# A change to a kernel

A Trainium2 kernel in raw Bass. Each change is traced through the code before it is run; then its result is given, and at the end why.

## The inputs

From the reference program:

~~~python
kernel_name = 'mk_prb_d1_jaxref_r8_d39e0a'
_drawn_inputs = setup_inputs
def setup_inputs(seed: int=0):
    np.random.seed(seed)
    _w = jnp.asarray
    def _L0_attn_setup():
        import jax, jax.numpy as jnp
        import numpy as np
        NUM_BUCKETS = 63
        def _rp_bucket(N):
            rel = jnp.arange(N)[None, :] - jnp.arange(N)[:, None]
            half = NUM_BUCKETS // 2
            return (jnp.clip(rel, -half, half) + half).astype(jnp.int32)
        key = jax.random.key(seed)
        ks = jax.random.split(key, 7)
        B, N, C, H = (4, 128, 128, 16)
        hd = C // H
        g = lambda k, shp, sc: jax.random.normal(k, shp, jnp.float32) * sc
        return {'x': g(ks[0], (B, N, C), 1.0), 'w_qkv': g(ks[1], (3 * C, C), C ** (-0.5)), 'w_proj': g(ks[2], (C, C), C ** (-0.5)), 'b_proj': jnp.zeros((C,), jnp.float32), 'rpe_q_table': g(ks[3], (H, hd, NUM_BUCKETS), 0.02), 'rpe_k_table': g(ks[4], (H, hd, NUM_BUCKETS), 0.02), 'rpe_v_table': g(ks[5], (H, NUM_BUCKETS, hd), 0.02)}
    _L0_attn_in = _L0_attn_setup()
    def _L0_ffn_setup():
        import jax, jax.numpy as jnp
        import numpy as np
        E = 64
        K = 6
        CAP = 64
        ROUTE_SCALE = 1.0
        key = jax.random.key(seed)
        ks = jax.random.split(key, 9)
        B, S, D, I = (2, 128, 128, 88)
        SI = 2 * I
        s = 0.02
        return {'x': jax.random.normal(ks[0], (B, S, D), jnp.float32), 'gate_w': jax.random.normal(ks[1], (E, D), jnp.float32) * s, 'gate_b': jnp.zeros((E,), jnp.float32), 'w1': jax.random.normal(ks[2], (E, I, D), jnp.float32) * s, 'w2': jax.random.normal(ks[3], (E, D, I), jnp.float32) * s, 'w3': jax.random.normal(ks[4], (E, I, D), jnp.float32) * s, 'ws1': jax.random.normal(ks[5], (SI, D), jnp.float32) * s, 'ws2': jax.random.normal(ks[6], (D, SI), jnp.float32) * s, 'ws3': jax.random.normal(ks[7], (SI, D), jnp.float32) * s}
    _L0_ffn_in = _L0_ffn_setup()
    _d = {'L0_attn_x': _L0_attn_in['x'], 'L0_attn_w_qkv': _L0_attn_in['w_qkv'], 'L0_attn_w_proj': _L0_attn_in['w_proj'], 'L0_attn_b_proj': _L0_attn_in['b_proj'], 'L0_attn_rpe_q_table': _L0_attn_in['rpe_q_table'], 'L0_attn_rpe_k_table': _L0_attn_in['rpe_k_table'], 'L0_attn_rpe_v_table': _L0_attn_in['rpe_v_table'], 'L0_ffn_gate_w': _L0_ffn_in['gate_w'], 'L0_ffn_gate_b': _L0_ffn_in['gate_b'], 'L0_ffn_w1': _L0_ffn_in['w1'], 'L0_ffn_w2': _L0_ffn_in['w2'], 'L0_ffn_w3': _L0_ffn_in['w3'], 'L0_ffn_ws1': _L0_ffn_in['ws1'], 'L0_ffn_ws2': _L0_ffn_in['ws2'], 'L0_ffn_ws3': _L0_ffn_in['ws3']}
    _x0 = _d['L0_attn_x']
    _d['L0_attn_x'] = jax.random.normal(jax.random.fold_in(jax.random.key(seed), 1), (4, 1024, 128), dtype=_x0.dtype)
    del _x0
    return _d
def setup_inputs(seed=0):
    import zlib
    import numpy as np
    out = dict(_drawn_inputs(seed))
    spreads = {'L0_attn_b_proj': (0.0, 0.367), 'L0_ffn_gate_b': (0.0, 0.8)}
    factors = {'L0_attn_rpe_q_table': 39.96,
     'L0_attn_rpe_k_table': 64.0,
     'L0_attn_rpe_v_table': 16.493,
     'L0_ffn_gate_w': 8.0,
     'L0_ffn_w1': 8.0,
     'L0_ffn_w2': 8.0,
     'L0_ffn_w3': 8.0,
     'L0_ffn_ws1': 8.0,
     'L0_ffn_ws2': 8.0,
     'L0_ffn_ws3': 8.0}
    for name, (base, spread) in spreads.items():
        noise = np.random.default_rng([zlib.crc32(name.encode()), seed]).standard_normal(out[name].shape)
        drawn = base * np.exp(spread * noise) if base else spread * noise
        out[name] = jnp.asarray(drawn.astype(out[name].dtype))
    for name, factor in factors.items():
        out[name] = (out[name] * factor).astype(out[name].dtype)
    return out
~~~

## The kernel

This version passes the check below. Parts that the changes do not touch are left out, as marked.

~~~python
import concourse.bass as bass
from concourse import mybir
from contextlib import ExitStack
class Sig:
    def __init__(self, sem):
        self.sem = sem
        self.n = 0
class Line:
    def __init__(self):
        self.q = []
        self.seen = {}
    def do(self, f, sig=None, by=1):
# ... lines 13 to 18 left out
    def dma(self, sig, out, in_):
        return self.do(lambda e: e.dma_start(out, in_), sig, 16)
    def wait(self, sig, n=None):
        n = sig.n if n is None else n
        if n and n > self.seen.get(id(sig), 0):
            self.seen[id(sig)] = n
            self.q.append(lambda e: e.wait_ge(sig.sem, n))
    def after(self, *tokens):
        for t in tokens:
            if t is not None:
                self.wait(*t)
# ... lines 30 to 32 left out
class Area:
    def __init__(self, arena, start, cols):
        self.arena, self.at, self.end = arena, start, start + cols
    def carve(self, cols, dt=mybir.dt.float32):
        n = (cols + 1) // 2 if dt is mybir.dt.bfloat16 else cols
        n = (n + 7) // 8 * 8
        v = self.arena[:, self.at:self.at + n]
        self.at += n
        assert self.at <= self.end, (self.at, self.end)
        return (v if dt is mybir.dt.float32 else v.bitcast(dt))[:, 0:cols]
    def area(self, cols):
        a = Area(self.arena, self.at, cols)
        self.at += cols
        assert self.at <= self.end, (self.at, self.end)
        return a
def fused_block(nc, x, w_qkvT, w_qk, w_projT, b_proj, rk, rq, rv, rvL, rvR, gate_wT, gate_b,
                w13, w2g, ws1T, ws3T, ws2T, cst, cmask, out):
    fp32 = mybir.dt.float32
# ... lines 51 to 55 left out
    T, NB, H, B = 4096, 32, 16, 4
    NU = B * H
    NT_ = 8 * NU
    LAG = 12
    MOE_AT = (16, 19, 25, 28, 29, 2, 0)
# ... lines 61 to 67 stand in the diff
    RL = 4
    OT_AT = (15, 18, 21, 24)
    VAL = (13, 17, 18)
    HD0, HD2 = 7, (9, 10, 11, 12, 13, 14)
    TD = (2, 0, 2, 1, 1, 3, 1, 1, 1, 0, 0, 2)
    DW0, DW2 = 3, (6, 8, 10)
# ... lines 74 to 86 stand in the diff
    T0d = scratch("T0d", [H, 255 * 8], fp32)
    TLd = scratch("TLd", [H, 159 * 8], fp32)
    TRd = scratch("TRd", [H, 159 * 8], fp32)
    DWd = scratch("DWd", [H, 128, 3072], fp32)
    PVd = scratch("PVd", [H, B, 128, 256], fp32)
    RSd = scratch("RSd", [H, B, 1024], fp32)
    OTd = scratch("OTd", [16, H, 8, 1024], fp32)
    OLd = scratch("OLd", [16, 1, 8, 1024], fp32)
    TX = T + 64
    XNd = scratch("XNd", [TX, 128], fp32)
    Wd = scratch("Wd", [TX * 64, 1], fp32)
    Yd = scratch("Yd", [TX, 128], fp32)
    SLd = scratch("SLd", [4096, 1], i32)
    ctx = ExitStack()
    with ctx:
        def sig(name):
            return Sig(ctx.enter_context(nc.semaphore(name)))
        arena = ctx.enter_context(nc.sbuf_tensor("arena", [128, 51 * 1024], fp32))
# ... lines 105 to 107 left out
        PE, ACTL, DVE, POOL, SP = Line(), Line(), Line(), Line(), Line()
        oPE, oACT, oDVE, oPOOL = sig("pe_done"), sig("act_done"), sig("dve_done"), sig("pool_done")
        pe = lambda f: PE.do(f, oPE)
        act = lambda f: ACTL.do(f, oACT)
        dve = lambda f: DVE.do(f, oDVE)
        pool = lambda f: POOL.do(f, oPOOL)
        ev = {}
        whole = Area(arena, 0, 51 * 1024)
        carve = whole.carve
# ... lines 117 to 122 left out
        mx = [carve(48).rearrange("p (n c) -> p n c", c=6) for _ in range(2)]
# ... lines 124 to 126 left out
        NT = carve(128, bf16)
        dump = [carve(192) for _ in range(2)]
        PVs = [carve(256) for _ in range(2)]
        Vs = carve(NB * 8)
        TK = [carve(3 * 128, bf16).rearrange("p (a n) -> p a n", a=3) for _ in range(2)]
# ... lines 132 to 136 left out
        KLR = [aKLR.carve(2048, bf16).rearrange("p (a n) -> p a n", a=2) for _ in range(3)]
        OTl = Area(arena, keep_at + 1024, 1024).carve(1024)
        QS = [aKLR.carve(T, bf16), None]
        K0 = [aKLR.carve(T + 64, bf16), None]
        NSL = 24
        aDS = whole.area(3072 + NSL * 288 + 96)
        DS = aDS.carve(3072)
        DWb = aDS.carve(NSL * 288 + 96)
        VB = [carve(2 * NB * 9).rearrange("p (a n c) -> p a n c", a=2, c=9) for _ in range(2)]
        aP = whole.area(3072)
        P = [aP.carve(1024) for _ in range(3)]
# ... lines 148 to 150 left out
        QS[1] = aR1.carve(T, bf16)
        K0[1] = aR1.carve(T + 64, bf16)
# ... lines 153 to 156 left out
        TT = [aR3.carve(192 * 8).rearrange("p (u d) -> p u d", d=8) for _ in range(2)]
# ... lines 158 to 160 left out
        XG = [aR3.carve(256).rearrange("p (a c) -> p a c", a=2) for _ in range(2)]
        XB = aR3.carve(256)
        W13 = [aR3.carve(704) for _ in range(2)]
        W2 = [aR3.carve(512).rearrange("p (e n) -> p e n", e=4) for _ in range(2)]
        EX = aR3.carve(256)
        HG = aR3.carve(256)
        YO = [aR3.carve(256).rearrange("p (a n) -> p a n", a=2) for _ in range(2)]
# ... lines 168 to 172 left out
        aR3.at = aR3.end - 128
        RC = aR3.carve(128).rearrange("p (b n) -> p b n", b=4)
        def again(a, cols):
            start = a.end - cols
            return Area(arena, start, cols)
        XT = again(aR1, 4128).carve(T)
        r2 = again(aR2, 6144)
        X = r2.carve(T).rearrange("p (n c) -> p n c", c=128)
        r0 = again(aWB, 6144)
        HT = [a.carve(1024).rearrange("p (a n) -> p a n", a=2) for a in (r2, r0)]
        ws13 = r2.carve(368)
        ws2 = r2.carve(256).rearrange("p (a n) -> p a n", a=2)
        gb = r2.carve(64)
        bp = r2.carve(128)
        n3 = aR3.end - (aR2.end)
        r3 = again(aR3, n3)
        XN = r3.carve(T).rearrange("p (n c) -> p n c", c=128)
# ... lines 190 to 201 left out
        tpad = r3.carve(6 * 127, bf16).rearrange("p (a n) -> p a n", a=6)
        r3.at = max(r3.at, again(aR3, n3).at + 2048 + 2 * NB * 66)
# ... lines 204 to 216 stand in the diff
        SB = q3.carve(NB * 66).rearrange("p (n c) -> p n c", c=66)
        Mk = q3.carve(2048, bf16).rearrange("p (n c) -> p n c", c=64)
# ... lines 219 to 233 left out
        dIn = [sig(f"dma_in{i}") for i in range(3)]
        dPc = [sig(f"dma_pieces{i}") for i in range(3)]
        dBand = sig("dma_bands_out")
        dVo, dXN, dTab = sig("dma_v_out"), sig("dma_xn_out"), sig("dma_tables_out")
        dC, dW, dInit, dY0 = sig("dma_constant_rows"), sig("dma_w_out"), sig("dma_init"), sig("dma_y_init")
# ... lines 239 to 245 left out
        def deviation(c):
            ACTL.after(ev["mv", c], tEps)
            ev["sd", c] = act(lambda e: e.activation(rstd[:, 4 * c:4 * c + 4], mv[:, 4 * c:4 * c + 4, 1], ACT.Sqrt, bias=eps))
        def norm(*tiles):
# ... lines 250 to 254 left out
            for n in tiles:
                ev["xn", c] = dve(lambda e, n=n: e.tensor_scalar(XN[:, n, :], X[:, n, :], mv[:, n, 0:1], rstd[:, n:n + 1],
                                                                 op0=ALU.subtract, op1=ALU.mult))
        def transposes(c):
            PE.after(tIdent, tPs, ev["xn", c], ev.get(("xt", c - 1)))
# ... lines 260 to 262 left out
        def transposed(c):
            ACTL.after(ev["tr", c])
            ev["xt", c] = act(lambda e: e.activation(XT[:, 512 * c:512 * c + 512], bank(0), ACT.Copy))
        bank_of = lambda k: bank((1, 2, 3, 4, 6)[k % 5])[:, 0:256 if k % 3 == 2 else 512]
        def product(k):
            c, t = divmod(k, 3)
            PE.after(ev["xt", c], ev.get(("r", k - 5)))
            o = bank_of(k)
# ... lines 271 to 280 left out
        def values(c):
            for i in range(2):
                PE.after(ev.get(("v", c - 1, i)), ev["wf"])
# ... lines 284 to 289 left out
        def values_out(c, i):
            o = bank(5 + 2 * i)[:, 0:384].rearrange("p (n c) -> p n c", c=192)
            n = slice(4 * c + 2 * i, 4 * c + 2 * i + 2)
            ACTL.after(ev["pv", c, i])
            ev["vs"] = t = act(lambda e: e.activation(VS[:, :, n, :].rearrange("p h n d -> p n h d"),
# ... lines 295 to 328 stand in the diff
            POOL.after(ev.get("xtused") if b else None)
            pool(lambda e: e.memset(K0[b][:, 0:32], 0.0))
            ev["edge", b] = pool(lambda e: e.memset(K0[b][:, 32 + T:64 + T], 0.0))
# ... lines 332 to 340 left out
        def spares_taken():
            return [(g, g.n) for _, g in spare]
        sB, sA, sAfree = sig("pe_scoresT"), sig("pe_scores"), sig("scores_read")
        sP, sPV, sWB = sig("p_ready"), sig("pe_pv"), sig("window_ready")
        sNM, sL = sig("neg_max"), sig("pe_left_edge")
        dPV = [sig(f"dma_pv{i}") for i in range(2)]
# ... lines 347 to 353 stand in the diff
        dDW = [sig(f"dma_dw{i}") for i in range(3)]
        dDWo, dOT = sig("dma_dw_out"), sig("dma_ot_out")
# ... lines 356 to 378 stand in the diff
            ev["TQ", h] = SP.dma(dTQ, TQ[0:48, 0:127], TQd[h])
            SP.after(ev.get(("B", 32 * (h - 1) - 1)), ev.get(("A", 32 * (h - 1) - 1)))
            for r, first, reps in ((0, 0, 3), (3, 1, 2), (5, 2, 1)):
                SP.dma(dQS[b], QS[b][8 * r:8 * r + 8 * reps, :], rows_of(QPd, h, first, reps, 0, c))
            SP.after(ev["const", b])
            ev["Q", h] = load_far(h, 0, dQS[b], QS[b][48:72, :], c)
        def load_k(h):
            b, c = h % 2, slice(0, T)
            k = slice(32, 32 + T)
            ev["TK", h] = SP.dma(dTK[b], TK[b][0:48, :, 0:127], TKd[h].unsqueeze(1).to_broadcast([48, 3, 127]))
            for r, first, reps in ((0, 0, 3), (3, 0, 2), (5, 0, 1)):
                SP.dma(dK0[b], K0[b][8 * r:8 * r + 8 * reps, k], rows_of(KPd, h, first, reps, 1, c))
            ev["K", h] = load_far(h, 1, dK0[b], K0[b][72:96, k], c)
# ... lines 392 to 394 left out
        def load_values(h):
            SP.after(ev.get(("VB", h - 1)), ev["vout"])
            ev["Vs", h] = SP.dma(dVs, Vs, Vd[h])
        def add_clipped(h, *sides):
            b = h % 2
            DVE.after(ev["Vs", h], ev.get(("PV", 32 * (h - 1) - 1)), ev["ones", b])
            for a in sides:
                ev["VB", h] = dve(lambda e, a=a: e.tensor_tensor(
                    VB[b][:, a, :, 0:8], Vs.rearrange("p (n d) -> p n d", d=8),
                    tvl[:, a, 8 * h:8 * h + 8].unsqueeze(1).to_broadcast([128, NB, 8]), ALU.add))
        def load_tables(h):
            b = h % 2
            SP.after(ev.get(("OTAB", h - 2)), ev["bands"], ev["wout"], ev["ranked"])
            for t, lo, n, w in ((T0d, 0, 128, 255), (TLd, 128, 32, 159), (TRd, 160, 32, 159)):
                src = bass.AP(tensor=t.tensor, offset=h * w * 8, ap=[[8, 128], [1, 8 * n]])
                ev["TT", h] = SP.dma(dTT[b], TT[b][:, lo:lo + n, :].rearrange("p u d -> p (u d)"), src)
        def load_klr(u):
            h, b = divmod(u, 4)
            s, k0 = u % 3, K0[h % 2]
# ... lines 414 to 420 stand in the diff
            SP.after(ev.get(("B", 8 * (u - 2) - 1)), ev.get(("Af", 16 * (u - 2) - 1)), ev["DWo", h], ev["zero", s])
            for g in range(4):
                v = DWb[32 * g:32 * g + 32, 8 * s * 288:(8 * s + 8) * 288].rearrange("p (n c) -> p n c", c=288)
                src = DWd[h].rearrange("(b n g) (s c) -> b g s n c", b=4, n=8, s=32)[b, g]
                ev["DW", u] = SP.dma(dDW[s], v[:, :, 96 + 32 * g:192 + 32 * g], src)
        def dw_expand(h):
            DVE.after(ev["TQ", h], ev.get(("DWq", h - 1)))
            p = TQ[0:48, 0:96].ap
            src = bass.AP(tensor=TQ.tensor, offset=TQ.offset, ap=[list(p[0])[:1] + [48], [1, 32], [1, 96]])
            ev["TQx", h] = dve(lambda e: e.tensor_copy(TQx[0:48, :, :], src))
        def dw_q(h, s0, ns):
# ... lines 432 to 434 left out
            for i in range(ns):
                s = s0 + i
                t = pe(lambda e, i=i, s=s: e.matmul(o[:, 96 * i:96 * i + 96], QS[b][0:72, s:s + 4065:32], TQx[0:72, 31 - s, :],
                                                    start=True, stop=True, skip_group_check=True))
            ev["DWq", h] = t
            ACTL.after(t, ev.get(("DWo", h - 1)))
            ACTL.do(lambda e: e.activation(DS[:, 96 * s0:96 * (s0 + ns)], o[:, 0:96 * ns], ACT.Copy), free)
            ev["DWqs", h] = spares_taken()
        def dw_k(h, k):
# ... lines 444 to 446 left out
            for i in range(16):
                c = 16 * k + i - 32
                a = 0 if c < 0 else 1 if c < 32 else 2
                t = pe(lambda e, i=i, a=a, c=c: e.matmul(
                    o[:, 32 * i:32 * i + 32], K0[b][0:96, 32 + c:32 + c + 4065:32], TK[b][0:96, a, 63 - c:95 - c],
# ... lines 452 to 464 left out
        def otab(h, c, b0=0, b1=4):
# ... lines 466 to 472 left out
            for kk in range(2):
                k = 2 * c + kk
                for part in range(2):
                    if part == 1 and not (k < 2 or k > 5):
                        continue
                    for tau in range(4):
                        oq = ob[32 * tau:32 * tau + 32, 128 * kk:128 * kk + 128]
                        p0 = 16 * k + 4 * tau
                        if part == 0:
                            u0 = 127 - p0 - 3
                            rhs = W[:, ns, 32 + p0:36 + p0].rearrange("p n q -> p q n")
                            o = oq.rearrange("p (q n) -> p q n", q=4)[:, :, ns]
                        else:
                            o4 = oq.rearrange("p (q b n) -> p q b n", q=4, b=4)
                            if k < 2:
                                u0 = 128 + 31 - p0 - 3
                                rhs = w4[:, b0:b1, 0:7, 160 + p0:164 + p0].rearrange("p b n q -> p q b n")
                                o = o4[:, :, b0:b1, 1:8]
                            else:
                                u0 = 160 + 127 - p0 - 3
# ... lines 493 to 515 left out
        def parts(ib, half):
            lo, hi = 512 * half, 512 * half + 512
            w0, w1 = max(0, 128 * ib - 32), min(1024, 128 * ib + 160)
            cut = ((False, 0, w0), (True, w0, w1), (False, w1, 1024))
            return [(w, max(a, lo), min(z, hi)) for w, a, z in cut if max(a, lo) < min(z, hi)]
        def a_half(n, half):
            u, ib = divmod(n, 8)
            h, b = divmod(u, 4)
# ... lines 524 to 526 left out
            lo, hi = 512 * half, 512 * half + 512
            PE.after(ev["Q", h], ev["K", h], ev["KLR", u], ev["const", hb], ev.get(("Af", t - 3)))
            lhs = QS[hb][0:KA, 1024 * b + 128 * ib:1024 * b + 128 * ib + 128]
            ops = []
            for kind, a, z in (("L", 0, 128 * ib), ("0", 128 * ib, 128 * ib + 128), ("R", 128 * ib + 128, 1024)):
                a, z = max(a, lo), min(z, hi)
                if a < z:
                    ops.append((a, z, K0[hb][0:KA, 32 + 1024 * b + a:32 + 1024 * b + z] if kind == "0"
                                else KLR[s][0:KA, "LR".index(kind), a:z]))
            for i, (a, z, rhs) in enumerate(ops):
                last = i == len(ops) - 1
                PE.do(lambda e, a=a, z=z, rhs=rhs, i=i, last=last: e.matmul(
                    ps[:, a - lo:z - lo], lhs, rhs, start=i == 0, stop=last, skip_group_check=True),
# ... lines 540 to 543 left out
            DVE.after(ev["A", n], ev["DW", u], ev.get(("Af", t - 2)))
            if ib == 0:
                DVE.after(ev.get(("NM", u - 2)), ev["mx"])
            c = 3 * half
            for w, a, z in parts(ib, half):
                if w:
                    ev["Af", t] = DVE.do(lambda e, a=a, z=z: e.tensor_tensor_reduce(
                        out=dump[t % 2][:, 0:z - a], in0=ps[:, a - lo:z - lo], in1=DWb[:, slot + a:slot + z],
                        scale=1.0, scalar=NEG, op0=ALU.add, op1=ALU.max, accum_out=m[:, ib, 3 * half:3 * half + 1]), sAfree)
                else:
                    c += 1
                    ev["Af", t] = DVE.do(lambda e, a=a, z=z, c=c: e.tensor_reduce(
                        out=m[:, ib, c:c + 1], in_=ps[:, a - lo:z - lo], axis=AX.X, op=ALU.max), sAfree)
# ... lines 557 to 562 left out
        def neg_max(u, read):
            m = mx[u % 2]
            def op(f, *tokens):
                def g():
                    DVE.after(ev.get(("NM", "last")), *[ev.get(t) if t[0] == "MT" else t for t in tokens])
# ... lines 568 to 571 left out
            op(lambda e: e.scalar_tensor_tensor(out=mr, in0=mm, scalar=-1.0, in1=NM[:, 0:8], op0=ALU.mult, op1=ALU.subtract))
            op(lambda e: e.tensor_copy(NM[:, 8:16], mr))
            op(lambda e: e.tensor_tensor(NM[:, 16:24], mr, NM[:, 8:16], ALU.subtract))
        def m_rows(u):
            h, b = divmod(u, 4)
            PE.after(ev["NM", u], ev["identb"])
            o, free = next_spare()
            ev["MT", u] = pe(lambda e: e.matmul(o[0:24, 0:128], NM[:, :], identb, start=True, stop=True))
            ACTL.after(ev["MT", u], ev.get(("M", u - 1)))
# ... lines 581 to 587 stand in the diff
            hb, s = h % 2, u % 3
            lo, hi = 512 * half, 512 * half + 512
            PE.after(ev["M", u], *ev.get(("Bf", n - 1, half), ()))
            ops = []
            for kind, a, z in (("R", 0, 128 * j), ("0", 128 * j, 128 * j + 128), ("L", 128 * j + 128, 1024)):
                a, z = max(a, lo), min(z, hi)
                if a < z:
                    if kind == "0":
                        lhs = K0[hb][0:KB, 32 + 1024 * b + 128 * j:32 + 1024 * b + 128 * j + 128]
                    else:
                        lhs = KLR[s][0:KB, "LR".index(kind), 128 * j:128 * j + 128]
                    ops.append((psB[:, a:z], lhs, QS[hb][0:KB, 1024 * b + a:1024 * b + z], False))
            def slot(ib, x0, rows):
                c = (8 * s + ib) * 288 + x0
                return DWb[rows, c:c + 128]
# ... lines 603 to 623 left out
            ACTL.after(t, ev.get(("PV", n - 3)), *(ev.get((k, i)) for k in ("zc", "zo") for i in (0, 1) if n < 3))
            ev["P", n] = ACTL.do(lambda e: e.activation(Pn[:, lo:hi], psB[:, lo:hi], ACT.Exp), sP)
            a, z = max(lo, 128 * j - 32), min(hi, 128 * j + 160)
            if a < z:
                if j == 0 and u % 4 == 0:
                    ACTL.after(ev.get(("OTAB", h - 2)), ev.get("residual"))
                W = WB[h % 2][:, n % 32, a - 128 * j + 32:z - 128 * j + 32]
                ACTL.do(lambda e: e.activation(W, psB[:, a:z], ACT.Exp), sWB)
            ev["WB", n] = (sWB, sWB.n)
            ev["Bf", n, half] = ev["P", n], ev["WB", n]
        def pv(n):
            u, j = divmod(n, 8)
            h, b = divmod(u, 4)
# ... lines 637 to 650 left out
            if j == 7:
# ... lines 652 to 655 left out
                if h >= HE:
                    L = SP if n + 1 < NT_ else ACTL
                    L.after(t)
                    late_sums(L, h, b, PVs[u % 2])
# ... lines 660 to 783 left out
        def load_terms(L, sg, o2, b0, b1, h0, h1, o=OTd, oh=0):
# ... lines 785 to 834 left out
        def late(b):
            L, f = (POOL, pool) if b == 1 else (DVE, dve)
# ... lines 837 to 922 left out
        def less_max(i):
# ... lines 924 to 926 left out
            else:
                chain(lambda e: e.tensor_tensor(LG[:, :, :], LG[:, :, :], bc(gm, 64), ALU.subtract))
        def exponentials():
            v = LG.rearrange("p n c -> p (n c)")
            ACTL.after(ev["chain"])
            ev["exp"] = act(lambda e: e.activation(v, v, ACT.Exp))
        def softmax(g):
# ... lines 934 to 940 left out
            t = pool(lambda e: e.tensor_tensor(SC[:, r, :], LG[:, r, :], gs[:, r].unsqueeze(2).to_broadcast([128, 8, 64]),
                                               ALU.mult))
            POOL.after(t)
            ev["sb", g] = pool(lambda e: e.tensor_tensor(SB[:, r, 0:64], SC[:, r, :],
                                                         gb.unsqueeze(1).to_broadcast([128, 8, 64]), ALU.add))
# ... lines 946 to 968 left out
        def weights_out(g):
            r = slice(8 * g, 8 * g + 8)
            SP.after(ev["w", g])
            ev["wout"] = SP.dma(dW, Wd[0:T * 64, :].rearrange("(n p e) o -> p n (e o)", p=128, e=64)[:, r], SC[:, r, :])
        def place(g):
# ... lines 974 to 982 left out
            b = DVE.do(lambda e: e.tensor_tensor(Z[:, r, :], b3, e1f.unsqueeze(1).to_broadcast([128, 8, 64]), ALU.add), free)
# ... lines 984 to 997 left out
        for k, o, i in ((0, mk, cmask), (0, tab[:, 0, :], rk), (0, tab[:, 1, :], rq),
                        (0, wnat[:, :, :], w_qk.rearrange("(a p) c -> p a c", p=128)), (0, wqkv[:, 0:384], w_qkvT), (0, wqkv[:, 384:448], gate_wT)):
# ... lines 1000 to 1006 stand in the diff
                        (2, ws13[:, 256:304], ws1T[:, 128:176]), (2, ws13[:, 320:368], ws3T[:, 128:176]),
                        (2, ws2[:, 0, :], ws2T[0:128, :]), (2, ws2[0:48, 1, :], ws2T[128:176, :]),
                        (2, tvl[:, 0, :], rvL.to_broadcast([128, 128])), (2, tvl[:, 1, :], rvR.to_broadcast([128, 128])),
                        (2, wproj, w_projT)):
# ... lines 1011 to 1017 stand in the diff
        tIdent = pool(lambda e: e.affine_select(out=ident, in_=ident, pattern=[[-1, 128]],
                                                compare_op=ALU.not_equal, fill=1.0, base=0, channel_multiplier=1))
# ... lines 1020 to 1027 stand in the diff
        operand_edges(0)
        DVE.after(tIdent)
        ev["identb"] = dve(lambda e: e.tensor_copy(identb, ident))
        tEps = dve(lambda e: e.memset(eps, EPS))
        POOL.wait(dIn[0])
# ... lines 1033 to 1036 left out
        POOL.after(pool(lambda e: e.tensor_tensor(tr[:, :, :], tab[:, :, :], tp[:, 0:2, :], ALU.subtract)))
        POOL.after(pool(lambda e: e.tensor_copy(tp[:, 2:4, :], tr[:, :, :])))
        POOL.after(pool(lambda e: e.tensor_tensor(tp[:, 4:6, :], tr[:, :, :], tp[:, 2:4, :], ALU.subtract)))
# ... lines 1040 to 1056 stand in the diff
        DVE.wait(dIn[0])
        DVE.after(ev["tab"])
        t = dve(lambda e: e.tensor_scalar(wqkv[:, 0:128], wqkv[:, 0:128], SCALE, None, op0=ALU.mult))
# ... lines 1060 to 1074 left out
        ACTL.after(t)
        ev["wf"] = act(lambda e: e.activation(WF.rearrange("p a n -> p (a n)"), bank(7)[:, 0:64], ACT.Copy))
# ... lines 1077 to 1084 left out
        for k in range(25):
            c, t = divmod(k, 3)
# ... lines 1087 to 1109 left out
            if k in BANDS:
                bands(BANDS.index(k))
            if 4 <= k < 16:
                SP.after(tPad)
                r, a = divmod(k - 4, 2)
# ... lines 1115 to 1124 left out
        SP.after(*pieces_out(), (dTab, dTab.n))
        load_head(0)
        load_klr(0)
        for c in range(XNC, 8):
# ... lines 1129 to 1136 stand in the diff
                POOL.after(ev["bands"])
                ev["zero", 0] = pool(lambda e: e.memset(DWb[:, 0:2304], 0.0))
            ev["bp", i] = pool(lambda e, i=i: e.tensor_tensor(X[:, 8 * i:8 * i + 8, :], X[:, 8 * i:8 * i + 8, :],
                                                              bp.unsqueeze(1).to_broadcast([128, 8, 128]), ALU.add))
# ... lines 1141 to 1161 left out
        pool(lambda e: e.iota(sinit[0:32, :], pattern=[[0, 2], [1, 64]], base=T, channel_multiplier=0))
# ... lines 1163 to 1165 left out
        SP.dma(dInit, XNd[T:TX, :], zrow[0:64, :])
        SP.dma(dInit, Wd[T * 64:TX * 64, :].rearrange("(p n) o -> p (n o)", n=64), zrow[0:64, 0:64])
        ev["init"] = SP.dma(dInit, Yd[T:TX, :], zrow[0:64, :])
# ... lines 1169 to 1176 left out
        for f in dw_tasks(0):
            f()
        exponentials()
# ... lines 1180 to 1187 stand in the diff
            softmax(g)
        POOL.after(ev["vout"])
        ev["zero", 1] = ev["zero", 2] = pool(lambda e: e.memset(DWb[:, 2304:NSL * 288 + 96], 0.0))
# ... lines 1191 to 1200 left out
        at = lambda h, st, *f: finish.setdefault(32 * h + st, []).extend(f)
# ... lines 1202 to 1221 left out
        for n in range(-LAG, NT_ + 2):
            na = n + LAG
            b_on, a_on = 0 <= n < NT_, na < NT_
            h, st = divmod(n, 32)
# ... lines 1226 to 1241 left out
            if n == L1:
# ... lines 1243 to 1247 left out
                pv(n - 1)
            if na % 8 == 1 and 1 <= na // 8 <= NU:
# ... lines 1250 to 1259 stand in the diff
                for f in todo[:TD[n + LAG]]:
                    f()
                del todo[:TD[n + LAG]]
            if route and (n < 0 and len(route) > RL or n >= R0 and (n - R0) % RSTEP == 0):
                route.pop(0)()
            elif place_ and n >= P0 and (n - P0) % PSTEP == 0:
# ... lines 1266 to 1268 left out
            if RE <= n < RE + 8:
                i = n - RE
                ev["residual"] = SP.dma(dY0, Yd[512 * i:512 * i + 512, :].rearrange("(n p) c -> p n c", p=128),
# ... lines 1272 to 1278 stand in the diff
                    dw_expand(h + 1)
                if st == (DW0 if h else HD0):
# ... lines 1281 to 1294 left out
            if n >= MOE_FROM and st in MOE_AT and moe:
                moe.pop(0)()
            for f in finish.get(n, ()):
# ... lines 1298 to 1318 left out
        def _(e):
            SP.emit(e)
        @block.scalar
        def _(e):
            ACTL.emit(e)
        @block.vector
        def _(e):
            DVE.emit(e)
        @block.gpsimd
        def _(e):
            POOL.emit(e)
        @block.tensor
        def _(e):
            PE.emit(e)
# ... lines 1333 to 1343 stand in the diff
                c[2 + side, qs] = 1
                if (side, m) == (0, 0):
                    c[4, qs, 0:32] = -1
                if (side, m) == (1, 3):
                    c[4, qs, 64:96] = -1
                if (side, m) == (0, 3):
# ... lines 1350 to 1357 stand in the diff
def arrays_of(inputs, np, bf16):
    def f(name):
        return np.asarray(inputs["L0_" + name])
    def t(a):
        return np.ascontiguousarray(np.swapaxes(a, -1, -2))
    c, mask = _constants()
    rv = np.ascontiguousarray(f("attn_rpe_v_table"))
    w1, w3 = (f(n).reshape(16, 4, 88, 128).transpose(0, 3, 1, 2).reshape(16, 128, 352) for n in ("ffn_w1", "ffn_w3"))
    w13 = np.ascontiguousarray(np.concatenate([w1, w3], axis=2))
    w2g = np.ascontiguousarray(f("ffn_w2").reshape(16, 4, 128, 88).transpose(0, 3, 1, 2).reshape(16, 88, 512))
    return {
        "x": np.ascontiguousarray(f("attn_x")).reshape(4096, 128),
        "w_qkvT": t(f("attn_w_qkv")), "w_qk": np.ascontiguousarray(f("attn_w_qkv")[0:256]),
        "w_projT": t(f("attn_w_proj")),
        "b_proj": np.ascontiguousarray(f("attn_b_proj")).reshape(1, 128),
        "rk": np.ascontiguousarray(f("attn_rpe_k_table")).reshape(128, 63),
        "rq": np.ascontiguousarray(f("attn_rpe_q_table")).reshape(128, 63),
        "rv": rv.reshape(16, 504),
        "rvL": np.ascontiguousarray(rv[:, 0, :]).reshape(1, 128),
        "rvR": np.ascontiguousarray(rv[:, 62, :]).reshape(1, 128),
        "gate_wT": t(f("ffn_gate_w")), "gate_b": np.ascontiguousarray(f("ffn_gate_b")).reshape(1, 64),
        "w13": w13, "w2g": w2g,
        "ws1T": t(f("ffn_ws1")), "ws3T": t(f("ffn_ws3")), "ws2T": t(f("ffn_ws2")),
        "cst": c.astype(bf16), "cmask": mask.astype(bf16),
    }
def kernel(**inputs):
# ... lines 1384 to 1393 left out
    out = nc.dram_tensor("out_0_dram", (4096, 128), _mybir.dt.float32, kind="ExternalOutput").ap()
# ... lines 1395 to 1397 left out
~~~

## The check

Each version is built for the chip and then run in the instruction-level simulator with its race detector on. The run must end, and the outputs must be finite and agree with the reference within bounds. A version can fail by a data race, a semaphore race, a deadlock, NaN or inf, wrong values, a read of memory that it has not written, or a refusal by the build. The simulator fills memory that was never written with NaN and refuses most reads of bytes that still belong to an earlier tile.

## Change 1, to the kernel above

~~~diff
--- before.py
+++ after.py
@@ -61,7 +61,7 @@
     MOE_FROM = 186
     XNC, NVO = 5, 1
     BANDS, NR = (5, 8, 11, 14), 2
-    C0, C1, X0, L1 = 1, 4, -7, 1
+    L1 = 1
     R0, RSTEP, P0, PSTEP, DISP = 2, 5, 24, 7, 51
     WO, RE = 18, 22
     MO = (3, 4, 5, 8)
@@ -74,13 +74,12 @@
     SCALE = 8.0 ** -0.5
     EPS = 1e-5
     NEG = -3.0e38
-    KA, KB = 99, 102
+    KA, KB = 108, 111
     def scratch(name, shape, dt):
         return nc.dram_tensor(name, shape, dt, kind="Internal").ap()
     QPd = scratch("QPd", [128, 3, T], bf16)
     KPd = scratch("KPd", [128, 3, T], bf16)
-    FUd = scratch("FUd", [64, 3, T], bf16)
-    FXd = scratch("FXd", [4, 64, 3, T], bf16)
+    FXd = scratch("FXd", [64, 12, T], bf16)
     TQd = scratch("TQd", [H, 48, 127], bf16)
     TKd = scratch("TKd", [H, 48, 127], bf16)
     Vd = scratch("Vd", [H, 128, NB * 8], fp32)
@@ -204,13 +203,13 @@
         LG = r3.carve(2048).rearrange("p (n c) -> p n c", c=64)
         VS = again(aDS, T).carve(T).rearrange("p (h n d) -> p h n d", h=H, d=8)
         rp = again(aWB, 6144)
-        PC = [[rp.carve(3 * n, bf16).rearrange("p (a n) -> p a n", a=3) for n in (512, 512, 256)] for _ in range(3)]
+        PC = [[rp.carve(3 * 512, bf16).rearrange("p (a n) -> p a n", a=3) for _ in range(2)] for _ in range(3)]
         Rs = again(aP, 3072).carve(3 * 512).rearrange("p (a n) -> p a n", a=3)
         rvs = Area(arena, aP.end - 1024, 1024).carve(63 * 8)
-        ds0 = Area(arena, aDS.end - (3072 + NSL * 288 + 96), 3072 + 2912)
-        T0s = ds0.carve(255 * 8)
-        TLs = ds0.carve(159 * 8)
-        TRs = ds0.carve(159 * 8)
+        dz = Area(arena, aDS.end - (3072 + NSL * 288 + 96), 3072)
+        PZ = [a.carve(12 * 256, bf16) for a in (dz, dz, rp)]
+        TB = DWb[:, 0:255 * 8]
+        T0s, TLs, TRs = TB[0:16, :], TB[32:48, 0:159 * 8], TB[64:80, 0:159 * 8]
         q3 = again(aR3, n3)
         RB = q3.carve(NB * 66).rearrange("p (n c) -> p n c", c=66)
         SC = q3.carve(2048).rearrange("p (n c) -> p n c", c=64)
@@ -295,34 +294,48 @@
                                                       o[:, :, 0:128].rearrange("p n (h d) -> p n h d", h=16), ACT.Copy))
             DVE.after(t)
             ev["v", c, i] = dve(lambda e: e.tensor_copy(LG[:, n, :], o[:, :, 128:192]))
+        def group_piece(c, piece):
+            v = PZ[c % 3]
+            return bass.AP(tensor=v.tensor, offset=v.offset + 256 * piece,
+                           ap=[list(v.ap[0]), [128, 2], [3 * 256 + 32, 4], [1, 32]])
+        def piece_of(k, i):
+            c, t = divmod(k, 3)
+            return PC[c % 3][t][:, i, :] if t < 2 else group_piece(c, i)
+        def like_piece(v, t):
+            return v if t < 2 else v.rearrange("p (n g s) -> p n g s", g=4, s=32)
         def first_piece(k):
             c, t = divmod(k, 3)
             n = 256 if t == 2 else 512
             ACTL.after(ev["pr", k])
             if c >= 3:
                 ACTL.wait(dPc[c % 3], 64 * (c // 3))
-            p = act(lambda e: e.activation(PC[c % 3][t][:, 0, :], bank_of(k), ACT.Copy))
+            if t == 2:
+                ACTL.after(ev["pz", c % 3])
+            b, p0 = like_piece(bank_of(k), t), piece_of(k, 0)
+            p = act(lambda e: e.activation(p0, b, ACT.Copy))
             DVE.after(p, ev.get(("p3", k - 3)))
-            ev["r", k] = dve(lambda e: e.tensor_tensor(Rs[:, t, 0:n], bank_of(k), PC[c % 3][t][:, 0, :], ALU.subtract))
+            ev["r", k] = dve(lambda e: e.tensor_tensor(like_piece(Rs[:, t, 0:n], t), b, p0, ALU.subtract))
         def other_pieces(k):
             c, t = divmod(k, 3)
             n = 256 if t == 2 else 512
+            r, p1, p2 = like_piece(Rs[:, t, 0:n], t), piece_of(k, 1), piece_of(k, 2)
             ACTL.after(ev["r", k])
-            p = act(lambda e: e.activation(PC[c % 3][t][:, 1, :], Rs[:, t, 0:n], ACT.Copy))
+            p = act(lambda e: e.activation(p1, r, ACT.Copy))
             POOL.after(p)
-            ev["p3", k] = pool(lambda e: e.tensor_tensor(PC[c % 3][t][:, 2, :], Rs[:, t, 0:n], PC[c % 3][t][:, 1, :], ALU.subtract))
+            ev["p3", k] = pool(lambda e: e.tensor_tensor(p2, r, p1, ALU.subtract))
             SP.after(ev["p3", k])
             if t < 2:
                 SP.dma(dPc[c % 3], (QPd, KPd)[t][:, :, 512 * c:512 * c + 512], PC[c % 3][t])
                 return
+            v = PZ[c % 3].rearrange("p (r n) -> p r n", r=12)
             for i in range(2):
-                SP.dma(dPc[c % 3], FUd[:, :, 512 * c + 256 * i:512 * c + 256 * i + 256], PC[c % 3][t][64 * i:64 * i + 64])
+                SP.dma(dPc[c % 3], FXd[:, :, 512 * c + 256 * i:512 * c + 256 * i + 256], v[64 * i:64 * i + 64])
         def pieces_out():
             return [(g, g.n) for g in dPc]
         def constant_rows(b):
             four = lambda v, lo, hi: v[lo:hi, :].unsqueeze(1).to_broadcast([hi - lo, 4, 1024])
-            SP.dma(dC, QS[b][48:99, :].rearrange("p (r n) -> p r n", r=4), four(cst[0], 48, 99))
-            SP.dma(dC, K0[b][48:102, 32:32 + T].rearrange("p (r n) -> p r n", r=4), four(cst[1], 48, 102))
+            SP.dma(dC, QS[b][72:108, :].rearrange("p (r n) -> p r n", r=4), four(cst[0], 72, 108))
+            SP.dma(dC, K0[b][48:111, 32:32 + T].rearrange("p (r n) -> p r n", r=4), four(cst[1], 48, 111))
             ev["const", b] = SP.dma(dC, TK[b][48:96, :, 0:127],
                                     cst[4, 48:96, 384:768].rearrange("p (a n) -> p a n", a=3)[:, :, 0:127])
         def operand_edges(b):
@@ -347,7 +360,7 @@
         dM = [sig(f"dma_m{i}") for i in range(2)]
         dQS = [sig(f"dma_qs{i}") for i in range(2)]
         dK0 = [sig(f"dma_k0{i}") for i in range(2)]
-        dTQ, dVs, dFX = sig("dma_tq"), sig("dma_vs"), sig("dma_far")
+        dTQ, dVs = sig("dma_tq"), sig("dma_vs")
         dTK = [sig(f"dma_tk{i}") for i in range(2)]
         dTT = [sig(f"dma_tt{i}") for i in range(2)]
         dKLR = [sig(f"dma_klr{i}") for i in range(3)]
@@ -356,23 +369,9 @@
         def rows_of(d, h, first, reps, step, c):
             return bass.AP(tensor=d.tensor, offset=(8 * h * 3 + first) * T + c.start,
                            ap=[[step * T, reps], [3 * T, 8], [1, c.stop - c.start]])
-        def far_rows(h, a):
-            return FUd[32 * a + 2 * h:32 * a + 2 * h + 2].rearrange("r a n -> (r a) n")
-        def group(v, g):
-            return v.rearrange("r (n g s) -> r g n s", g=4, s=32)[:, g]
-        def clear_far(i):
-            v = FXd.rearrange("g r a n -> (g r a n)").rearrange("(i k n) -> i k n", i=8, k=8)[i]
-            ev["clear"] = SP.dma(dFX, v, cst[4, 0:48, :].rearrange("r n -> (r n)").unsqueeze(0).to_broadcast([8, 48 * 1024]))
-        def expand_far(g):
-            SP.after(ev["clear"], *pieces_out())
-            ev["FX"] = SP.dma(dFX, group(FXd[g].rearrange("r a n -> (r a) n"), g), group(FUd.rearrange("r a n -> (r a) n"), g))
         def load_far(h, a, sg, o, c):
-            if h == 0:
-                for g in range(4):
-                    t = SP.dma(sg, group(o[6 * g:6 * g + 6, :], g), group(far_rows(h, a)[:, c], g))
-                return t
-            SP.after(ev["FX"])
-            return SP.dma(sg, o, FXd[:, 32 * a + 2 * h:32 * a + 2 * h + 2, :, c].rearrange("g r a n -> g (r a) n"))
+            SP.after(*pieces_out())
+            return SP.dma(sg, o, FXd[32 * a + 2 * h:32 * a + 2 * h + 2, :, c].rearrange("r k n -> (r k) n"))
         def load_q(h):
             b, c = h % 2, slice(0, T)
             SP.after(ev.get(("TQx", h - 1)))
@@ -414,7 +413,8 @@
             SP.after(ev.get(("B", 8 * (u - 2) - 1)), ev.get(("A", 8 * (u - 2) - 1)), ev["K", h])
             c = slice(32 + 1024 * b, 32 + 1024 * b + 1024)
             SP.dma(dKLR[s], KLR[s][0:48, :, :], k0[0:48, c].unsqueeze(1).to_broadcast([48, 2, 1024]))
-            ev["KLR", u] = SP.dma(dKLR[s], KLR[s][96:99, :, :], FUd[32 + 2 * h:34 + 2 * h, :, 1024 * b:1024 * b + 1024].rearrange("r a n -> a r n"))
+            far = FXd[32 + 2 * h:34 + 2 * h, :, 1024 * b:1024 * b + 1024]
+            ev["KLR", u] = SP.dma(dKLR[s], KLR[s][96:108, :, :], far.rearrange("r k n -> k r n"))
         def load_dw(u):
             h, b = divmod(u, 4)
             s = u % 3
@@ -581,7 +581,7 @@
             t = ACTL.do(lambda e: e.activation(NT[0:24, :], o[0:24, 0:128], ACT.Copy), free)
             L = SP if u + 1 < NU else ACTL
             L.after(t)
-            ev["M", u] = L.dma(dM[u % 2], QS[h % 2][99:102, 1024 * b:1024 * b + 1024], NT[0:24, :])
+            ev["M", u] = L.dma(dM[u % 2], QS[h % 2][108:111, 1024 * b:1024 * b + 1024], NT[0:24, :])
         def b_half(n, half):
             u, j = divmod(n, 8)
             h, b = divmod(u, 4)
@@ -1000,7 +1000,7 @@
             SP.dma(dIn[k], o, i)
         for i in range(1, 8):
             SP.dma(dX[i], X[:, 4 * i:4 * i + 4, :], xv[:, 4 * i:4 * i + 4, :])
-        for k, o, i in ((1, rvs[0:16, :], rv),
+        for k, o, i in ((1, rvs[0:16, :], rv), (1, rvs[32:48, :], rv), (1, rvs[64:80, :], rv),
                         (2, gb, gate_b.to_broadcast([128, 64])),
                         (2, bp, b_proj.to_broadcast([128, 128])),
                         (2, ws13[:, 0:128], ws1T[:, 0:128]), (2, ws13[:, 128:256], ws3T[:, 0:128]),
@@ -1011,7 +1011,7 @@
             SP.dma(dIn[k], o, i)
         SP.dma(dC, TQx[48:72, :, :], cst[4, 48:72, 0:96].unsqueeze(1).to_broadcast([24, 32, 96]))
         for s in range(3):
-            for lo, hi in ((48, 96), (99, 102)):
+            for lo, hi in ((48, 96), (108, 111)):
                 SP.dma(dC, KLR[s][lo:hi, :, :], cst[2:4, lo:hi, :].rearrange("a r n -> r a n"))
         constant_rows(0)
         POOL.after(pool(lambda e: e.memset(ident, 0.0)))
@@ -1020,8 +1020,9 @@
         for i in range(4):
             tPs = dve(lambda e, i=i: e.memset(psum[:, 1024 * i:1024 * i + 1024], 0.0))
         ev["pad"] = pool(lambda e: e.memset(ws13[:, 304:320], 0.0))
-        for v in (T0s, TLs, TRs):
-            tBand = pool(lambda e, v=v: e.memset(v[0:16, :], 0.0))
+        for i in range(3):
+            ev["pz", i] = pool(lambda e, i=i: e.memset(PZ[i].bitcast(fp32), 0.0))
+        tBand = pool(lambda e: e.memset(TB, 0.0))
         for b in range(2):
             ev["mx"] = pool(lambda e, b=b: e.memset(mx[b].rearrange("p n c -> p (n c)"), NEG))
             ev["ones", b] = pool(lambda e, b=b: e.memset(VB[b][:, :, :, 8:9], 1.0))
@@ -1040,17 +1041,20 @@
         pool(lambda e: e.tensor_copy(tpad[:, :, 32:95], tp[:, :, :]))
         pool(lambda e: e.tensor_copy(tpad[:, :, 0:32], tp[:, :, 0:1].to_broadcast([128, 6, 32])))
         tPad = pool(lambda e: e.tensor_copy(tpad[:, :, 95:127], tp[:, :, 62:63].to_broadcast([128, 6, 32])))
-        rv3 = rvs[0:16, :].rearrange("p (n d) -> p n d", d=8)
-        t0, tl, trr = (v[0:16, :].rearrange("p (n d) -> p n d", d=8) for v in (T0s, TLs, TRs))
+        rv3 = rvs.rearrange("p (n d) -> p n d", d=8)
+        t0, tl, trr = (v.rearrange("p (n d) -> p n d", d=8) for v in (T0s, TLs, TRs))
         def bands(k):
             POOL.after(tBand, (dIn[1], dIn[1].n))
-            o, i, z, n = ((t0[:, 96:159, :], rv3, 0, 63), (t0[:, 159:255, :], rv3[:, 62:63, :].to_broadcast([16, 96, 8]), 0, 96),
-                          (tl[:, 128:159, :], rv3[:, 0:31, :], 0, 31), (trr[:, 0:31, :], rv3[:, 32:63, :], 62, 31))[k]
-            t = pool(lambda e: e.tensor_tensor(o, i, rv3[:, z:z + 1, :].to_broadcast([16, n, 8]), ALU.subtract))
+            r0, r1, r2 = rv3[0:16], rv3[32:48], rv3[64:80]
+            o, i, z, n = ((t0[:, 96:159, :], r0, r0[:, 0:1, :], 63),
+                          (t0[:, 159:255, :], r0[:, 62:63, :].to_broadcast([16, 96, 8]), r0[:, 0:1, :], 96),
+                          (tl[:, 128:159, :], r1[:, 0:31, :], r1[:, 0:1, :], 31),
+                          (trr[:, 0:31, :], r2[:, 32:63, :], r2[:, 62:63, :], 31))[k]
+            t = pool(lambda e: e.tensor_tensor(o, i, z.to_broadcast([16, n, 8]), ALU.subtract))
             if k == 3:
                 SP.after(t)
                 for d, v in ((T0d, T0s), (TLd, TLs), (TRd, TRs)):
-                    ev["bands"] = SP.dma(dBand, d, v[0:16, :])
+                    ev["bands"] = SP.dma(dBand, d, v)
         stats_of(0, 1, 2, 3)
         deviation(0)
         norm(0, 1, 2, 3)
@@ -1129,8 +1133,6 @@
             SP.after(ev["xn", c])
             ev["xnout"] = SP.dma(dXN, XNd[512 * c:512 * c + 512, :].rearrange("(n p) c -> p n c", p=128),
                                  XN[:, 4 * c:4 * c + 4, :])
-        for i in range(C0):
-            clear_far(i)
         POOL.after((dIn[2], dIn[2].n), ev["xn", 7])
         for i in range(4):
             if i == 1:
@@ -1180,8 +1182,6 @@
         load_dw(0)
         SP.after(ev["vs"])
         ev["vout"] = SP.dma(dVo, vd[:, :, 32 * NVO:256], vs[:, :, 32 * NVO:256])
-        for i in range(C0, C1):
-            clear_far(i)
         for f in todo[PRE[3]:PRE[3] + 1]:
             f()
         for g in range(4):
@@ -1250,10 +1250,6 @@
                 while nm_ops:
                     nm_ops.pop(0)()
                 m_rows(na // 8 - 1)
-            if n + LAG + C1 < 8:
-                clear_far(n + LAG + C1)
-            elif X0 <= n < X0 + 4:
-                expand_far(n - X0)
             if n == -5:
                 load_values(0)
             if n < 0:
@@ -1272,7 +1268,7 @@
                                         X[:, 4 * i:4 * i + 4, :])
             if n == DISP:
                 dispatch()
-            if n == 64:
+            if n == MOE_FROM - 24:
                 load_experts(0)
             if n >= 0 and h + 1 < H:
                 if st == (DW0 if h else HD0) - 1:
@@ -1333,11 +1329,11 @@
 def _constants():
     import numpy as np
     g = (np.arange(1024) // 32) % 4
-    c = np.zeros((5, 102, 1024), np.float32)
+    c = np.zeros((5, 111, 1024), np.float32)
     for piece in range(3):
         for side in range(2):
             for m in range(4):
-                r = 6 * m + 3 * side + piece
+                r = 12 * side + 3 * m + piece
                 qs, ks = 48 + r, 72 + r
                 c[0, ks] = (g >= m + 2) if side == 0 else (g <= m - 2)
                 c[1, qs] = (g <= m - 2) if side == 0 else (g >= m + 2)
@@ -1350,8 +1346,8 @@
                     c[4, ks, 384:512] = -1
                 if (side, m) == (1, 0):
                     c[4, ks, 640:768] = -1
-    c[0, 96:99] = 1
-    c[1:4, 99:102] = 1
+    c[0, 96:108] = 1
+    c[1:4, 108:111] = 1
     p, q = np.arange(128)[:, None], np.arange(32)[None]
     mask = (p // 8) == (q // 2)
     return c, mask.astype(np.float32)
~~~

### Trace

1. The hunks, in order.
- Constants `C0, C1, X0` are dropped; `KA, KB` go from 99, 102 to 108, 111.
- `FUd` is removed; `FXd` becomes [64, 12, T].
- `PC` loses its third piece; `PZ` (3 × 3072 bf16) is new, two in `dz` (the `DS` columns), one in `rp`; the band tables move to `TB = DWb[:, 0:2040]` at partitions 0, 32, 64.
- `group_piece` scatters the far pieces into `PZ`; `ACTL.after(ev["pz", c % 3])` is added; two DMAs on `dPc` write `FXd`.
- `constant_rows`: `QS` rows 72:108, `K0` rows 48:111.
- `dFX`, `clear_far`, `expand_far` are removed; `load_far` is one DMA after `pieces_out()`.
- `load_klr` fills `KLR` rows 96:108; the M rows go to `QS` 108:111.
- `rv` is loaded three times; `KLR` constants 108:111; Pool memsets of `PZ` and `TB`.
- `bands` reads per-quadrant copies; `load_experts(0)` moves from n = 64 to 162.
- `_constants`: 111 rows, `r = 12 * side + 3 * m + piece`.

2. Space. In `rp`: 6 × 768 fp32 columns = 4608, plus `PZ[2]` 1536 = 6144, equal to the area; 24576 bytes of 24576, so `self.at <= self.end` holds. In `dz`: 2 × 1536 = 3072 of 3072. `DWb` has 24 × 288 + 96 = 7008 columns, enough for 2040.

3. Does `VS` overlap `PZ` or `TB`? `aDS` is 10080 columns. `VS = again(aDS, T)` starts at 10080 − 4096 = 5984. `dz` covers 0:3072, and `TB` covers 3072:5112. All three are disjoint.

4. Does `group_piece` place data correctly and stay in the row? Offset = 256·piece + 128·n + 800·g + s. Since 800·g = 256·3g + 32g, the element lands in row 3g + piece of the [12, 256] view, column 128n + 32g + s, which is its original column. Largest: piece 2, n 1, g 3, s 31 gives 512 + 128 + 2400 + 31 = 3071 < 3072. `like_piece` gives [128, 2, 4, 32] on the bank and on `Rs`, the same shape. Dim 0 is `v.ap[0]`, one row step. Pool touches only `Rs` and `PZ`, both SBUF. The unwritten positions come from the memset and the same positions are rewritten for c = 0, 3, 6, so the zeros persist.

5. Row meaning. `load_far` reads `FXd[32a + 2h : +2]` as "(r k)": row 12·side + 3g + piece, which is the new `r` with m = g. The old order was "g (r a)" = 6m + 3·side + piece, matching the old `r`. The `c[4, qs]` and `c[4, ks]` entries follow `qs`, `ks` computed from `r`. For `KLR` 96:108, "r k n -> k r n" puts 12 rows on partitions and side on dim 1; each column is nonzero only in its group's 3 rows, and `c[0, 96:108] = 1` sums them to the former 3-row value. `K0` rows 96:108 come from `cst[1]`, zero there as rows 96:99 were. Rows 108:111 are ones in `c[1:4]`, paired with M in `QS` 108:111. `KA = 108` excludes M, `KB = 111` includes it; both are under 128. The arithmetic is unchanged.

6. Who writes `QS` rows 48:72 now that the constant DMA skips them? `load_far(h, 0, dQS[b], QS[b][48:72, :], c)` writes all 24 × T, zeros included, for every h, head 0 too. `K0` 72:96 is written by the constant DMA and then by `load_far`; `SP.after(ev["const", b])` stands in `load_q` on SP, the same ordering as before, and its caller `load_head` is left out.

7. `dPc` counts. Per c: t = 0, t = 1 one DMA each, t = 2 two: 4 × 16 = 64, agreeing with `64 * (c // 3)`. c = 3 waits 64, c = 6 waits 128, c = 7 waits `dPc[1]` 128. ACT's `p0` write follows that wait; `p1` is later on ACT; Pool's `p2` follows `POOL.after(p)`. The DMAs follow `SP.after(ev["p3", k])`, which chains back through `p1`, `ev["r", k]` and `p0`, and `p0` follows `ev["pz"]`. Reuse of `PZ` is ordered.

8. `PZ[0]`, `PZ[1]` alias `DS`. Does the first write of `DS` follow the last `FXd` DMAs out of them (c = 6, 7)? `dw_q` writes `DS` on ACT after `t`, a matmul reading `QS[b][0:72]`, whose rows 48:72 arrive only by `load_far`, issued after `SP.after(*pieces_out())`. The PE wait at the head of `dw_q` is left out; it must cover `ev["Q", h]`, the last DMA on `dQS`, since the operand was loaded that way before. `SP.after(*pieces_out(), (dTab, dTab.n))` precedes `load_head(0)`, so the chain reaches all three `dPc`.

9. `TB` aliases `DWb[:, 0:2304]`. The memset `ev["zero", 0]` follows `POOL.after(ev["bands"])`, the token of the third `dBand` DMA, value 48, so all three reads have landed. `load_dw` waits `ev["zero", s]`. `bands` waits `tBand` before writing, and `SP.after(t)` at k = 3 names the last Pool op, whose count on `oPOOL` includes the earlier three. Columns 2040 lie inside 2304, clear of `ev["zero", 1]`.

10. Band operands. k = 2 uses partitions 32:48 for output and both inputs; k = 3 uses 64:80; starts are 0, 32, 64 and equal within each op. `rvs[32:48]` and `rvs[64:80]` are written by the new DMAs on `dIn[1]`, and the wait is the full `dIn[1].n` = 48 plus whatever the omitted lines add. Only those partitions are read. Widths: 159·8 = 1272 match `TLd`, `TRd`. The subtrahends `r1[:, 0:1]` and `r2[:, 62:63]` equal the old z = 0 and 62.

11. Removed waits. `expand_far` carried `SP.after(ev["clear"], *pieces_out())` and `load_far` carried `SP.after(ev["FX"])`; they guarded only `FXd` and `FUd`. The new reader in `load_klr` waits `ev["K", h]`, itself issued after `pieces_out()`. `FXd` is written in full: 64 rows × 12 × 8 chunks of 512. No `ev["FX"]` or `ev["clear"]` remains in the printed lines.

12. The `PZ[2]` memset in `aWB`. `rp` was already filled by `PC`, and `HT[1]` takes only 0:1024. The tail 4608:6144 was partly `PC` before (old total 5760). Later `WB` writes come from ACT after scores that depend on `ev["Q"]`, hence after `pieces_out()`. The carving of `aWB` is left out.

13. `load_experts(0)` at n = 162, before `MOE_FROM = 186`: the first MoE step falls at n = 186 or later (st 28 at n = 188), so its token exists when needed. A later issue can only come after more of the earlier users of `W13`, `W2`; its body is left out.

14. Weighing. No certain fault was found in space, shapes, indices, counts or values. The riskiest new access is the ACT write to `DS` over `PZ[0]`, `PZ[1]`, closed by `SP.after(*pieces_out(), (dTab, dTab.n))` through the Q load; next is `TB` in `DWb`, closed by `POOL.after(ev["bands"])`. The forecast is a pass, with a data race on aliased SBUF the likeliest failure otherwise.

Verdict before the run: it passes the check (chance of passing: 80 in 100).

### Result

The version failed with a data race.

~~~text
RaceCondition: Serialization hazard (Pool instruction with Q7 core 2 reading SBUF partitions 32-47 then Pool instruction with Q7 core 0 reading SBUF partitions 32-47): the earlier instruction is Pool instruction #39 and engine Pool is only synchronized with Pool instructions through #35 when the current instruction issues; two Q7 cores both reading, or both writing, the same 16 SBUF partitions at the same time can corrupt data and hang the Pool engine (seen on trn2 hardware). Make the Pool engine wait for the earlier instruction's completion before it issues the current one.
Earlier instruction:
I-11503 :  PL TensorTensor wait:S[act_done]>=41 out=[dt.bfloat16@arena_set+53952:[[104448, 128], [1, 512]]] in=[dt.float32@arena_set+23136:[[52224, 128], [1, 512]], dt.bfloat16@arena_set+53440:[[104448, 128], [1, 512]]] op=AluOpType.subtract  update:S[pool_done]++1
Current instruction:
I-11504 :  PL TensorTensor out=[dt.float32@arena_set+1686656:[[52224, 16], [1, 248]]] in=[dt.float32@arena_set+1695840:[[52224, 16], [1, 248]], dt.float32@arena_set+1695840:[[52224, 16], [0, 31], [1, 8]]] op=AluOpType.subtract  update:S[pool_done]++1
~~~

## Trying a fix

The message names two neighbouring Pool instructions. I-11503, instruction #39, is a full 128-partition subtract with 512 columns and bf16 output: the `ev["p3", k]` operation of `other_pieces`. I-11504 covers 16 partitions and 248 columns, 31·8; its output offset 1686656 is 32·52224 + 15488, so it is `bands(2)` on `tl` at partitions 32:48. Q7 cores count from the operand's start: core 2 reads partitions 32-47 in the first, core 0 in the second. `POOL.after(tBand, (dIn[1], dIn[1].n))` does not wait for #39. Moving the operands of `bands(2)` and `bands(3)`, inputs included, to starts 32 and 64 set this off; previously they started at 0. `bands(3)` has the same slip with core 4 and core 0, and the full-width operation after either band faces it in reverse. A repair needs a Pool wait on both sides of the shifted operations; placing it inside `bands` covers all these pairs and keeps the new layout.

~~~diff
--- before.py
+++ after.py
@@ -1045,5 +1045,5 @@
         t0, tl, trr = (v.rearrange("p (n d) -> p n d", d=8) for v in (T0s, TLs, TRs))
         def bands(k):
-            POOL.after(tBand, (dIn[1], dIn[1].n))
+            POOL.after(tBand, (dIn[1], dIn[1].n), (oPOOL, oPOOL.n))
             r0, r1, r2 = rv3[0:16], rv3[32:48], rv3[64:80]
             o, i, z, n = ((t0[:, 96:159, :], r0, r0[:, 0:1, :], 63),
@@ -1052,4 +1052,5 @@
                           (trr[:, 0:31, :], r2[:, 32:63, :], r2[:, 62:63, :], 31))[k]
             t = pool(lambda e: e.tensor_tensor(o, i, z.to_broadcast([16, n, 8]), ALU.subtract))
+            POOL.after(t)
             if k == 3:
                 SP.after(t)
~~~

The new count on `oPOOL` includes every earlier `pool` operation, so the preceding full-width work has completed when a band issues. `POOL.after(t)` makes the band complete before the next Pool instruction. Both waits name increments already issued by Pool itself, so they add no cycle, count or space. The remaining risk is a later fault hidden by this stop, chiefly in the aliased `PZ`, `TB` or `aWB` bytes, whose users are partly left out. A pass is likelier than not. Chance of passing: 82 in 100.

The patched version passed the check.

The run confirms that the check's hazard is gone; it was not run on a chip, and no run tested either wait alone. The patch cures the fault and keeps the three-quadrant layout. It gives up the overlap of Pool's cores before and after each band, also around `bands(0)` and `bands(1)`, where the operands at `[0:16]` leave partitions 0-15 to core 0 and need no added order.

## Why change 1 failed

The deciding rule comes from the message: two Q7 cores may not both read, or both write, the same 16 partitions at once, even in different columns. The Trainium skill, "GPSIMD Engine Reference", agrees that consecutive Pool instructions are no barrier between cores. Before the change every band operand was `[0:16]`, served by core 0 in the wide operations too. On a trn2 chip, whether the cores meet depends on timing.

The trace in hindsight. Step 10 visited the lines and accepted the new partitions with "starts are 0, 32, 64 and equal within each op". It checked who wrote `rvs`, the widths and the subtrahends, but not what the new starts change for the neighbours on the Pool queue.

No step asked which Q7 core serves `TB[32:48]` or what Pool issues beside `bands(k)`. The printed code shows `bands` called in the `range(25)` loop and waiting only on `tBand` and `dIn[1]`. It also shows the 128-partition `p3` operations waiting only on ACT's `p`. The exact call order is left out, but no printed wait joins the two.

Step 9 touched Pool order only for `SP.after(t)`, for `bands` after `tBand` and for the memset after `ev["bands"]`, never for `bands` against `p3`. Step 14 ranked SBUF aliasing as the main risk; the patched version keeps the aliased layout, adds only waits of Pool on its own work, and passes, and the message names two reads of different columns, so aliasing was not the fault.

To carry over. When a change moves the start partition of a Pool operand, count the Q7 cores from the new start, and compare them with those of the Pool instructions that may still run before or after it. Where two different cores would both read, or both write, the same 16 partitions, the later instruction needs a wait for the earlier one's completion, even if the bytes do not overlap. A core that reads bytes which another core wrote needs that wait too. Where the same core serves the shared partitions in both instructions, this rule asks for no wait.
